# A change to a kernel

A Trainium2 kernel in Tile for eight cores. Each change is traced through the code before it is run; then its result is given, and at the end why.

## The inputs

From the reference program:

~~~python
kernel_name = 'mk_prb_d1_jaxref_r8_6e9a6e'
~~~

The reference program's inputs, by name, type and shape, before any split over the cores:

~~~text
L0_attn_x: bfloat16 [16, 256, 256]
L0_attn_wq: bfloat16 [256, 256]
L0_attn_wk: bfloat16 [256, 256]
L0_attn_wv: bfloat16 [256, 256]
L0_attn_wo: bfloat16 [256, 256]
L0_attn_fq1_w: bfloat16 [16, 16]
L0_attn_fq1_b: bfloat16 [16]
L0_attn_fq2_w: bfloat16 [16, 16]
L0_attn_fq2_b: bfloat16 [16]
L0_attn_fk1_w: bfloat16 [16, 16]
L0_attn_fk1_b: bfloat16 [16]
L0_attn_fk2_w: bfloat16 [16, 16]
L0_attn_fk2_b: bfloat16 [16]
L0_attn_norm_w: bfloat16 [16]
L0_ffn_router_w: bfloat16 [8, 256]
L0_ffn_gate_w: bfloat16 [8, 512, 256]
L0_ffn_up_w: bfloat16 [8, 512, 256]
L0_ffn_down_w: bfloat16 [8, 256, 512]
~~~

## The kernel

This version passes the check below.

~~~python
from contextlib import ExitStack
from concourse import mybir
BF = mybir.dt.bfloat16
F32 = mybir.dt.float32
ALU = mybir.AluOpType
ACTF = mybir.ActivationFunctionType
AX = mybir.AxisListType
ENG = mybir.EngineType
ALL = ("core_a", "core_b", "hbm")
GROUPS = [list(range(8))]
CAP = 128
def input_shard_spec():
    return {
        "L0_attn_x": (ALL, None, None),
        "L0_ffn_gate_w": (ALL, None, None),
        "L0_ffn_up_w": (ALL, None, None),
        "L0_ffn_down_w": (ALL, None, None),
    }
def kernel(tc, ins, outs):
    nc = tc.nc
    V, S, G, T = nc.vector, nc.scalar, nc.gpsimd, nc.tensor
    x, out = ins["L0_attn_x"], outs[0]
    with tc.sbuf_pool(name="cst", bufs=1) as cp, tc.sbuf_pool(name="rot", bufs=2) as rp, tc.psum_pool(
        name="ps", bufs=4
    ) as pp, ExitStack() as es:
        order = es.enter_context(ExitStack())
        order.enter_context(tc.manual_schedule(engines={ENG.PE, ENG.DVE, ENG.Activation, ENG.Pool}))
        def mm(shape, dt=F32):
            return pp.tile(shape, dt, name="mm", tag="mm", bufs=7)
        def sb(name, shape, dt=BF):
            return cp.tile(shape, dt, name=name)
        gw = sb("gw", [128, 4, 256])
        uw = sb("uw", [128, 4, 256])
        dw = sb("dw", [128, 2, 512])
        xs = sb("xs", [128, 4, 256])
        wn = sb("wn", [128, 4, 2, 256])
        fw = sb("fw", [16, 4, 16])
        fb = sb("fb", [16, 5])
        rw = sb("rw", [8, 256])
        nc.sync.dma_start(
            out=xs[:].rearrange("p (b s) d -> p b s d", b=2), in_=x[:, :, :].rearrange("b (s p) d -> p b s d", p=128)
        )
        S.dma_start(out=uw[:], in_=ins["L0_ffn_up_w"][0].rearrange("(a p) h -> p a h", p=128))
        nc.sync.dma_start(out=gw[:], in_=ins["L0_ffn_gate_w"][0].rearrange("(a p) h -> p a h", p=128))
        nc.sync.dma_start(out=rw[:], in_=ins["L0_ffn_router_w"][:, :])
        for i, n in enumerate(["fq1", "fq2", "fk1", "fk2"]):
            nc.sync.dma_start(out=fw[:, i, :], in_=ins[f"L0_attn_{n}_w"][:, :])
        for i, n in ((2, "wv"), (1, "wk"), (0, "wq"), (3, "wo")):
            (nc.sync if i == 3 else S).dma_start(
                out=wn[:, i], in_=ins[f"L0_attn_{n}"][:, :].rearrange("(a p) d -> p a d", p=128)
            )
        ones = sb("ones", [128, 128])
        ident = sb("ident", [128, 128])
        rep = sb("rep", [16, 128])
        bd = sb("bd", [128, 128])
        bdq = sb("bdq", [128, 128])
        cmask = sb("cmask", [128, 64])
        upper = sb("upper", [128, 128])
        em4 = sb("em4", [128, 4], F32)
        emask = sb("emask", [128, 2], F32)
        lmask = sb("lmask", [128, 8, 8], F32)
        mhalf = sb("mhalf", [128, 32], F32)
        slot = sb("slot", [128, CAP])
        V.memset(ones[:], 1.0)
        V.memset(mhalf[:], -0.5)
        V.memset(em4[:], 1.0)
        V.memset(lmask[:], 1.0)
        def asel(o, i, pat, op, base, cm):
            G.affine_select(out=o, in_=i, pattern=pat, compare_op=op, fill=0.0, base=base, channel_multiplier=cm)
        asel(ident[:], ones[:], [[1, 128]], ALU.is_equal, 0, -1)
        G.dma_start(out=dw[:], in_=ins["L0_ffn_down_w"][0].rearrange("(a p) h -> p a h", p=128))
        asel(rep[:], ones[0:16, :], [[0, 8], [1, 16]], ALU.is_equal, 0, -1)
        asel(bd[:], ones[:], [[-16, 8], [0, 16]], ALU.is_ge, 0, 1)
        asel(bd[:], bd[:], [[16, 8], [0, 16]], ALU.is_ge, 15, -1)
        asel(lmask[:], lmask[:], [[1, 8], [-1, 8]], ALU.is_gt, 0, 0)
        asel(upper[:], ones[:], [[1, 128]], ALU.is_gt, 0, -1)
        G.iota(slot[:], pattern=[[1, CAP]], base=1, channel_multiplier=0, allow_small_or_imprecise_dtypes=True)
        asel(em4[:], em4[:], [[-32, 4]], ALU.is_ge, 0, 1)
        asel(em4[:], em4[:], [[32, 4]], ALU.is_ge, 15, -1)
        G.dma_start(out=fb[:, 0:1], in_=ins["L0_attn_fq1_b"][:].unsqueeze(1))
        def late_constants():
            for i, n in enumerate(["fq2_b", "fk1_b", "fk2_b", "norm_w"]):
                G.dma_start(out=fb[:, i + 1 : i + 2], in_=ins[f"L0_attn_{n}"][:].unsqueeze(1))
            for a in range(2):
                asel(cmask[a * 64 : a * 64 + 64, :], ones[a * 64 : a * 64 + 64, 0:64], [[1, 64]], ALU.is_ge, 0, -1)
        gum = sb("gum", [128, 4, 512])
        dm = sb("dm", [128, 4, 256])
        gua = sb("gua", [128, 8, 4, 512])
        da = sb("da", [128, 8, 4, 256])
        osb = sb("osb", [128, 4, 256])
        oall = [sb(f"oall{b}", [128, 8, 512]) for b in range(4)]
        most = sb("most", [16, 1], F32)
        mosts = sb("mosts", [16, 8, 1], F32)
        def busy(n):
            ps = mm([128, 128])
            for _ in range(n):
                T.matmul(ps[:], lhsT=ones[:], rhs=ones[:], start=True, stop=True)
        st = sb("st", [128, 4, 6], F32)
        mv = sb("mv", [128, 4, 2], F32)
        rs = sb("rs", [128, 4], F32)
        nm = sb("nm", [128, 4], F32)
        nr = sb("nr", [128, 4], F32)
        xn = sb("xn", [128, 4, 256])
        xT = sb("xT", [128, 2, 512])
        xnT = sb("xnT", [128, 2, 512])
        rwT = sb("rwT", [128, 2, 8])
        sw = sb("sw", [128, 8], F32)
        lg = sb("lg", [128, 4, 8], F32)
        pr = sb("pr", [128, 4, 8], F32)
        wk = sb("wk", [128, 4, 8], F32)
        wkb = sb("wkb", [128, 4, 8])
        keep = sb("keep", [128, 4, 8])
        slots = sb("slots", [128, 4, 8])
        mx = sb("mx", [128, 4], F32)
        sm = sb("sm", [128, 4], F32)
        gt = sb("gt", [128, 4, 8, 8], F32)
        eq = sb("eq", [128, 4, 8, 8], F32)
        def transposed(dst, src, eng):
            for k in range(2):
                ps = mm([128, 512], BF)
                for t in range(4):
                    T.transpose(ps[:, t * 128 : t * 128 + 128], src[:, t, k * 128 : k * 128 + 128], ident[:])
                eng[k](dst[:, k, :], ps[:])
        busy(22)
        for t in range(4):
            V.bn_stats(st[:, t, :], xs[:, t, :])
        for t in range(4):
            V.bn_aggr(mv[:, t, :], st[:, t, :])
        V.tensor_scalar_add(rs[:], mv[:, :, 1], 1e-5)
        G.tensor_tensor(out=rs[:], in0=rs[:], in1=mhalf[:, 0:4], op=ALU.pow)
        V.tensor_scalar_mul(nm[:], mv[:, :, 0], -1.0)
        transposed(xT, xs, (S.copy, V.tensor_copy))
        for w, src in enumerate((gw, uw)):
            for k in range(2):
                ps = mm([128, 512], BF)
                for a in range(4):
                    T.transpose(ps[:, a * 128 : a * 128 + 128], src[:, a, k * 128 : k * 128 + 128], ident[:])
                (V.tensor_copy if k else S.copy)(gum[:, w * 2 + k, :], ps[:])
        for c in range(2):
            ps = mm([128, 2, 256], BF)
            for a in range(2):
                for k in range(2):
                    T.transpose(
                        ps[:, a, k * 128 : k * 128 + 128],
                        dw[:, k, (2 * c + a) * 128 : (2 * c + a) * 128 + 128],
                        ident[:],
                    )
            (V.tensor_copy if c else S.copy)(dm[:, 2 * c : 2 * c + 2, :], ps[:])
        late_constants()
        cc = es.enter_context(
            tc.collective(
                replica_groups=GROUPS, shared_outs=[gua[:], da[:], mosts[:]] + [o[:] for o in oall], sems=7
            )
        )
        def gather(dst, src, sem):
            i = cc.remote_dma_broadcast_einops(dst, src, remote_sem=sem, repeat="R p f -> S p R f")
            cc.wait_inc(sem, i, acquire=[dst])
        gather(gua[:].rearrange("p r a f -> p r (a f)"), gum[:].rearrange("p a f -> p (a f)"), cc.sems[0])
        gather(da[:].rearrange("p r a f -> p r (a f)"), dm[:].rearrange("p a f -> p (a f)"), cc.sems[1])
        vb = sb("vb", [128, 4, 16, 2, 16])
        G.memset(vb[:], 0.0)
        ps = mm([128, 2, 8], BF)
        for k in range(2):
            T.transpose(ps[:, k, :], rw[:, k * 128 : k * 128 + 128], ident[0:8, 0:8])
        V.tensor_copy(rwT[:], ps[:])
        busy(6)
        psw = mm([128, 8])
        for k in range(2):
            T.matmul(psw[:], lhsT=ones[:], rhs=rwT[:, k], start=k == 0, stop=k == 1)
        psl = mm([128, 4, 8])
        for t in range(4):
            for k in range(2):
                T.matmul(psl[:, t], lhsT=xT[:, k, t * 128 : t * 128 + 128], rhs=rwT[:, k], start=k == 0, stop=k == 1)
        V.tensor_copy(sw[:], psw[:])
        def wide(a):
            return a.unsqueeze(2).broadcast_to([128, 4, 8])
        def center():
            for t in range(4):
                V.scalar_tensor_tensor(lg[:, t], sw[:], nm[:, t : t + 1], psl[:, t], op0=ALU.mult, op1=ALU.add)
        def choose(b):
            ts = slice(2 * b, 2 * b + 2)
            p, g, q = pr[:, ts], gt[:, ts], eq[:, ts]
            pj = p.unsqueeze(2).broadcast_to([128, 2, 8, 8])
            pe = p.unsqueeze(3).broadcast_to([128, 2, 8, 8])
            lm = lmask[:].unsqueeze(1).broadcast_to([128, 2, 8, 8])
            return [
                lambda: V.tensor_tensor(out=q, in0=pj, in1=pe, op=ALU.is_equal),
                lambda: V.tensor_tensor(out=g, in0=pj, in1=pe, op=ALU.is_gt),
                lambda: V.tensor_tensor(out=q, in0=q, in1=lm, op=ALU.mult),
                lambda: V.tensor_tensor(out=g, in0=g, in1=q, op=ALU.add),
                lambda: V.tensor_tensor(out=g, in0=g, in1=pj, op=ALU.mult),
                lambda: V.tensor_reduce(out=wk[:, ts], in_=g, axis=AX.X, op=ALU.add),
                lambda: V.tensor_single_scalar(keep[:, ts], wk[:, ts], 0.9, op=ALU.is_le),
                lambda: enlist(b),
                lambda: V.tensor_tensor(out=wkb[:, ts], in0=keep[:, ts], in1=p, op=ALU.mult),
            ]
        def enlist(b):
            ps = mm([128, 2, 8])
            for t in range(2):
                T.matmul(ps[:, t], lhsT=upper[:], rhs=keep[:, 2 * b + t], start=True, stop=t == 0)
            T.matmul(ps[:, 1], lhsT=ones[:], rhs=keep[:, 2 * b], start=False, stop=True)
            ts = slice(2 * b, 2 * b + 2)
            V.scalar_tensor_tensor(slots[:, ts], ps[:], 1.0, keep[:, ts], op0=ALU.add, op1=ALU.mult)
        chain = iter(
            [
                center,
                lambda: V.tensor_tensor(out=lg[:], in0=lg[:], in1=wide(rs[:]), op=ALU.mult),
                lambda: V.tensor_reduce(out=mx[:], in_=lg[:], axis=AX.X, op=ALU.max),
                lambda: V.tensor_tensor(out=lg[:], in0=lg[:], in1=wide(mx[:]), op=ALU.subtract),
                lambda: S.activation(pr[:], lg[:], ACTF.Exp),
                lambda: V.tensor_reduce(out=sm[:], in_=pr[:], axis=AX.X, op=ALU.add),
                lambda: V.reciprocal(sm[:], sm[:]),
                lambda: V.tensor_tensor(out=pr[:], in0=pr[:], in1=wide(sm[:]), op=ALU.mult),
                *choose(0),
                *choose(1),
            ]
        )
        def router(n):
            for _ in range(n):
                next(chain)()
        frep = sb("frep", [16, 4, 8, 16])
        fbd = sb("fbd", [128, 4, 128])
        bias = sb("bias", [128, 5], F32)
        wt = sb("wt", [128, 5, 2, 256])
        wot = sb("wot", [128, 2, 256])
        q = sb("q", [128, 2, 512])
        kk = sb("kk", [128, 2, 512])
        qeo = sb("qeo", [128, 2, 2, 512])
        kt = sb("kt", [128, 4, 256])
        def fold(i):
            wi, f = ((0, 0), (0, 1), (1, 2), (1, 3), (2, None))[i]
            ps = mm([128, 2, 256])
            for k in range(2):
                for g in range(2):
                    T.matmul(
                        ps[:, k, g * 128 : g * 128 + 128],
                        lhsT=wn[:, wi, g, k * 128 : k * 128 + 128],
                        rhs=ident[:] if f is None else fbd[:, f],
                        start=True,
                        stop=True,
                    )
            S.copy(wt[:, i], ps[:])
        def project(dst, b, g):
            pa, pb = mm([128, 512]), mm([128, 512])
            for pt, i in ((pa, b), (pb, b + 1)):
                for k in range(2):
                    T.matmul(
                        pt[:],
                        lhsT=wt[:, i, k, g * 128 : g * 128 + 128],
                        rhs=xnT[:, k, :],
                        start=k == 0,
                        stop=k == 1,
                    )
            t1 = rp.tile([128, 512], BF, name="t1")
            S.activation(t1[:], pa[:], ACTF.Identity, bias=bias[:, b : b + 1])
            V.scalar_tensor_tensor(dst[:, g], pb[:], bias[:, b + 1 : b + 2], t1[:], op0=ALU.add, op1=ALU.mult)
        def values(t):
            ps = mm([128, 16, 16])
            for k in range(2):
                T.matmul(ps[:], lhsT=xnT[:, k, t * 128 : t * 128 + 128], rhs=wt[:, 4, k], start=k == 0, stop=k == 1)
            S.copy(vb[0:64, t, :, 0, :], ps[0:64])
            S.copy(vb[64:128, t, :, 1, :], ps[64:128])
        over = sb("over", [1, 1], mybir.dt.int32)
        def longest():
            ps = mm([16, 2, 8])
            for t in range(4):
                T.matmul(ps[:, t // 2], lhsT=ones[:, 0:16], rhs=keep[:, t], start=t % 2 == 0, stop=t % 2 == 1)
            V.tensor_reduce(out=most[:], in_=ps[:], axis=AX.XY, op=ALU.max)
            gather(mosts[:], most[:], cc.sems[6])
        def overflow():
            V.tensor_reduce(out=over[:], in_=mosts[0:1], axis=AX.XY, op=ALU.max)
        hot = sb("hot", [128, 4, 8, CAP])
        spread = sb("spread", [CAP, 4, 8, 128])
        xe = sb("xe", [128, 2, 8, 2, CAP])
        ws = sb("ws", [CAP, 2, 8], F32)
        def mark(ids, t):
            V.tensor_tensor(
                out=hot[:, t],
                in0=ids[:].unsqueeze(1).broadcast_to([128, 8, CAP]),
                in1=slots[:, t].unsqueeze(2).broadcast_to([128, 8, CAP]),
                op=ALU.is_equal,
            )
        def route_x(b, e):
            ps = mm([128, 2, 2, CAP])
            for d in range(2):
                for k in range(2):
                    for t in range(2):
                        T.matmul(
                            ps[:, d, k],
                            lhsT=xn[:, 2 * b + t, k * 128 : k * 128 + 128],
                            rhs=hot[:, 2 * b + t, e + d],
                            start=t == 0,
                            stop=t == 1,
                        )
            (V.tensor_copy if e % 4 == 2 else S.copy)(xe[:, b, e : e + 2], ps[:])
        def route_y(b):
            ps = mm([CAP, 8])
            for e in range(8):
                for t in range(2):
                    T.matmul(
                        ps[:, e : e + 1],
                        lhsT=hot[:, 2 * b + t, e],
                        rhs=wkb[:, 2 * b + t, e : e + 1],
                        start=t == 0,
                        stop=t == 1,
                    )
            V.tensor_copy(ws[:, b], ps[:])
            for t in range(2 * b, 2 * b + 2):
                ps = mm([CAP, 8, 128], BF)
                for e in range(8):
                    T.transpose(ps[:, e], hot[:, t, e], ident[:])
                (V.tensor_copy if t % 2 else S.copy)(spread[:, t], ps[:])
        oT = sb("oT", [128, 2, 512])
        kvs = sb("kvs", [128, 2, 2, 3, 128])
        sT = sb("sT", [128, 2, 4, 2, 2, 2, 64])
        def states(b):
            for g in range(2):
                ps = mm([128, 3, 8, 16])
                for j in range(3):
                    for i in range(j + 1):
                        t, a = 2 * b + i // 2, i % 2
                        T.matmul(
                            ps[:, j],
                            lhsT=kt[:, t, g * 128 : g * 128 + 128],
                            rhs=vb[:, t, g * 8 : g * 8 + 8, a, :],
                            start=i == 0,
                            stop=i == j,
                        )
                V.tensor_tensor(
                    out=kvs[:, b, g],
                    in0=ps[:].rearrange("p j h e -> p j (h e)"),
                    in1=bd[:].unsqueeze(1).broadcast_to([128, 3, 128]),
                    op=ALU.mult,
                )
        def scores(b, half):
            pss = {r: mm([128, 2, 2, 2, 64]) for r in (2 * half, 2 * half + 1)}
            for tt in range(2):
                for g in range(2):
                    for a in range(2):
                        c0 = (2 * b + tt) * 128 + a * 64
                        for r in pss:
                            T.matmul(
                                pss[r][a * 64 : a * 64 + 64, tt, g],
                                lhsT=kk[r * 32 : r * 32 + 32, g, c0 : c0 + 64],
                                rhs=qeo[r * 32 : r * 32 + 32, g, :, c0 : c0 + 64],
                                start=True,
                                stop=True,
                            )
            for r in pss:
                V.tensor_tensor(
                    out=sT[:, b, r].rearrange("p a b c f -> p (a b c) f"),
                    in0=pss[r][:].rearrange("p a b c f -> p (a b c) f"),
                    in1=cmask[:].unsqueeze(1).broadcast_to([128, 8, 64]),
                    op=ALU.mult,
                )
        def heads(b):
            po = mm([128, 2, 16, 16])
            for tt in range(2):
                rows = po[tt * 64 : tt * 64 + 64]
                t = 2 * b + tt
                first = True
                for a in range(2):
                    j = 2 * tt + a
                    if j == 0:
                        continue
                    for g in range(2):
                        c0 = t * 128 + a * 64
                        T.matmul(
                            rows[:, a, g * 8 : g * 8 + 8],
                            lhsT=q[:, g, c0 : c0 + 64],
                            rhs=kvs[:, b, g, j - 1],
                            start=first,
                            stop=False,
                            skip_group_check=True,
                        )
                        first = False
                for h in range(16):
                    p, par = h // 2, h % 2
                    T.matmul(
                        rows[:, :, h, :],
                        lhsT=sT[:, b, p % 4, tt, p // 4, par, :],
                        rhs=vb[:, t, h],
                        start=False,
                        stop=h == 15,
                        skip_group_check=True,
                    )
            sq = rp.tile([128, 32, 16], F32, name="sq")
            ob = rp.tile([128, 32, 16], F32, name="ob")
            ms = rp.tile([128, 32], F32, name="ms")
            on = rp.tile([128, 2, 256], BF, name="on")
            pv = po[:].rearrange("p a h e -> p (a h) e")
            S.activation(sq[:], pv, ACTF.Square, scale=0.25)
            S.copy(ob[:], pv)
            V.tensor_reduce(out=ms[:], in_=sq[:], axis=AX.X, op=ALU.add)
            V.tensor_scalar_add(ms[:], ms[:], 1e-5)
            G.tensor_tensor(out=ms[:], in0=ms[:], in1=mhalf[:], op=ALU.pow)
            G.tensor_tensor(
                out=on[:].rearrange("p a (h e) -> p (a h) e", e=16),
                in0=ob[:],
                in1=ms[:].unsqueeze(2).broadcast_to([128, 32, 16]),
                op=ALU.mult,
            )
            return on
        def turn(b, on):
            ps = mm([128, 2, 2, 128], BF)
            for k in range(2):
                for a in range(2):
                    T.transpose(ps[:, k, a], on[:, a, k * 128 : k * 128 + 128], ident[:])
            for k in range(2):
                dst = oT[:, k, b * 256 : b * 256 + 256].rearrange("p (t a c) -> p a t c", t=2, a=2)
                V.tensor_copy(dst, ps[:, k].rearrange("p a (t c) -> p a t c", t=2))
        def hidden(b, e):
            pg, pu = mm([128, 4, CAP]), mm([128, 4, CAP])
            for pt, o in ((pg, 0), (pu, 2)):
                for i in range(4):
                    for k in range(2):
                        T.matmul(
                            pt[:, i],
                            lhsT=gua[:, e, o + k, i * 128 : i * 128 + 128],
                            rhs=xe[:, b, e, k],
                            start=k == 0,
                            stop=k == 1,
                        )
            sg = rp.tile([128, 4, CAP], BF, name="sg")
            h = rp.tile([128, 4, CAP], BF, name="h", bufs=3)
            S.activation(sg[:], pg[:], ACTF.Silu)
            V.tensor_tensor(out=h[:], in0=pu[:], in1=sg[:], op=ALU.mult)
            return h
        def down(b, e, h):
            py = mm([CAP, 256])
            for i in range(4):
                T.matmul(py[:], lhsT=h[:, i], rhs=da[:, e, i], start=i == 0, stop=i == 3)
            y = rp.tile([CAP, 256], BF, name="y", bufs=3)
            S.activation(y[:], py[:], ACTF.Copy, scale=ws[:, b, e : e + 1])
            return y
        def scatter(b, e, y, acc):
            for t in range(2):
                T.matmul(
                    acc[:, t],
                    lhsT=spread[:, 2 * b + t, e],
                    rhs=y[:],
                    start=e == 0 and t == 0,
                    stop=e == 7,
                    skip_group_check=True,
                )
        def experts(b, after=()):
            acc = pp.tile([128, 2, 256], F32, name="acc", tag="acc", bufs=1)
            hs, ys = {}, {}
            for i in range(10):
                if i < 8:
                    hs[i] = hidden(b, i)
                if 0 <= i - 1 < 8:
                    ys[i - 1] = down(b, i - 1, hs[i - 1])
                if 0 <= i - 2:
                    scatter(b, i - 2, ys[i - 2], acc)
                for at, fn in after:
                    if at == i:
                        fn(acc)
            return acc
        def center_x(t):
            if t == 2:
                S.activation(xn[:, t], xs[:, t], ACTF.Identity, bias=nr[:, t : t + 1], scale=rs[:, t : t + 1])
            else:
                (G if t == 3 else V).tensor_scalar(
                    xn[:, t], xs[:, t], nm[:, t : t + 1], rs[:, t : t + 1], op0=ALU.add, op1=ALU.mult
                )
        router(1)
        V.tensor_tensor(out=nr[:], in0=nm[:], in1=rs[:], op=ALU.mult)
        router(2)
        for t in (3, 2, 0):
            center_x(t)
        router(2)
        center_x(1)
        V.tensor_copy(frep[:], fw[:].unsqueeze(2).broadcast_to([16, 4, 8, 16]))
        psf = mm([128, 4, 128])
        for i in range(4):
            T.matmul(psf[:, i], lhsT=frep[:, i].rearrange("p a b -> p (a b)"), rhs=rep[:], start=True, stop=True)
        fold(4)
        router(2)
        transposed(xnT, xn, (S.copy, V.tensor_copy))
        router(2)
        V.tensor_tensor(
            out=fbd[:, 1:4], in0=psf[:, 1:4], in1=bd[:].unsqueeze(1).broadcast_to([128, 3, 128]), op=ALU.mult
        )
        router(2)
        V.tensor_scalar_mul(bdq[:], bd[:], 0.25)
        router(1)
        V.tensor_tensor(out=fbd[:, 0], in0=psf[:, 0], in1=bdq[:], op=ALU.mult)
        fold(2)
        fold(3)
        ps = mm([128, 5])
        T.matmul(ps[:], lhsT=rep[:], rhs=fb[:], start=True, stop=True)
        router(2)
        V.tensor_copy(bias[:], ps[:])
        router(1)
        V.tensor_scalar_mul(bias[:, 0:1], bias[:, 0:1], 0.25)
        router(1)
        mark(slot, 0)
        router(1)
        mark(slot, 1)
        project(kk, 2, 0)
        project(kk, 2, 1)
        V.tensor_reduce(out=emask[:, 0:1], in_=em4[:], axis=AX.X, op=ALU.add)
        V.tensor_scalar(emask[:, 1:2], emask[:, 0:1], -1.0, 1.0, op0=ALU.mult, op1=ALU.add)
        fold(0)
        fold(1)
        for t in range(4):
            values(t)
        route_x(0, 0)
        route_x(0, 2)
        project(q, 0, 0)
        route_x(0, 4)
        route_x(0, 6)
        project(q, 0, 1)
        route_y(0)
        for g in range(2):
            for par in range(2):
                V.tensor_scalar_mul(qeo[:, g, par], q[:, g], emask[:, par : par + 1])
        for t in range(0, 4, 2):
            ps = mm([128, 2, 256], BF)
            for d in range(2):
                for g in range(2):
                    c0 = (t + d) * 128
                    T.transpose(ps[:, d, g * 128 : g * 128 + 128], kk[:, g, c0 : c0 + 128], ident[:])
            (V.tensor_copy if t else S.copy)(kt[:, t : t + 2], ps[:])
        states(0)
        def weights_o():
            ps = mm([128, 2, 256], BF)
            for k in range(2):
                for o in range(2):
                    T.transpose(ps[:, k, o * 128 : o * 128 + 128], wn[:, 3, o, k * 128 : k * 128 + 128], ident[:])
            S.activation(wot[:], ps[:], ACTF.Copy, scale=bias[:, 4:5])
        on = {}
        def attend(b):
            on[b] = heads(b)
        ov = out[:, :, :].rearrange("(r b) (s p) d -> p b r s d", r=8, p=128)
        def project_out(b, acc):
            for t in range(2):
                for k in range(2):
                    T.matmul(
                        acc[:, t],
                        lhsT=oT[:, k, (2 * b + t) * 128 : (2 * b + t) * 128 + 128],
                        rhs=wot[:, k],
                        start=False,
                        stop=False,
                        skip_group_check=True,
                    )
                T.matmul(
                    acc[:, t], lhsT=ident[:], rhs=xs[:, 2 * b + t], start=False, stop=False, skip_group_check=True
                )
        def finish(b, acc):
            V.tensor_copy(osb[:, 2 * b], acc[:, 0])
            S.copy(osb[:, 2 * b + 1], acc[:, 1])
        def send(b, o):
            gather(oall[o][:], osb[:, 2 * b : 2 * b + 2].rearrange("p t d -> p (t d)"), cc.sems[2 + o])
            for t in range(2):
                for r in range(2):
                    nc.sync.dma_start(
                        out=ov[:, b, 4 * r : 4 * r + 4, t],
                        in_=oall[o][:, 4 * r : 4 * r + 4, t * 256 : t * 256 + 256],
                    )
        acc = None
        for b in range(2):
            if b == 0:
                acc = experts(
                    0,
                    (
                        (0, lambda _: router(2)),
                        (0, lambda _: scores(0, 0)),
                        (1, lambda _: router(2)),
                        (1, lambda _: scores(0, 1)),
                        (2, lambda _: router(2)),
                        (2, lambda _: states(1)),
                        (3, lambda _: router(3)),
                        (2, lambda _: attend(0)),
                        (3, lambda _: scores(1, 0)),
                        (4, lambda _: scores(1, 1)),
                        (5, lambda _: attend(1)),
                        (5, lambda _: mark(slot, 2)),
                        (6, lambda _: mark(slot, 3)),
                        (7, lambda _: route_x(1, 0)),
                        (8, lambda _: route_x(1, 2)),
                        (4, lambda _: weights_o()),
                        (8, lambda _: turn(0, on[0])),
                        (8, lambda _: longest()),
                        (9, lambda acc: project_out(0, acc)),
                        (9, lambda _: route_y(1)),
                    ),
                )
            else:
                acc = experts(
                    1,
                    (
                        (0, lambda _: route_x(1, 4)),
                        (1, lambda _: route_x(1, 6)),
                        (2, lambda _: turn(1, on[1])),
                        (3, lambda _: overflow()),
                        (4, lambda acc: project_out(1, acc)),
                    ),
                )
            finish(b, acc)
            send(b, b)
        order.close()
        rv = nc.values_load(over[:], min_val=0, max_val=256)
        with tc.If(rv > CAP):
            for n in range(1, 2):
                rest = sb(f"rest{n}", [128, CAP])
                V.tensor_scalar_add(rest[:], slot[:], float(n * CAP))
                for b in range(2):
                    for t in range(2):
                        mark(rest, 2 * b + t)
                    for e in range(0, 8, 2):
                        route_x(b, e)
                    route_y(b)
                    acc = experts(b)
                    V.tensor_tensor(
                        out=osb[:, 2 * b : 2 * b + 2], in0=acc[:], in1=osb[:, 2 * b : 2 * b + 2], op=ALU.add
                    )
            for b in range(2):
                send(b, 2 + b)
~~~

## The check

Each version is built for the chip and then run in the instruction-level simulator with its race detector on. The run must end, and the outputs must be finite and agree with the reference within bounds. A version can fail by a data race, a semaphore race, a deadlock, NaN or inf, wrong values, a read of memory that it has not written, or a refusal by the build. The simulator fills memory that was never written with NaN and refuses most reads of bytes that still belong to an earlier tile. Tile gives a tile its slot at its first write; tiles of one tag take their slots in the order in which the code first writes them, while other ready work may be reordered; a deadlock over slots is found when the kernel is built.

## Change 1, to the kernel above

~~~diff
--- before.py
+++ after.py
@@ -146,7 +146,6 @@
                         ident[:],
                     )
             (V.tensor_copy if c else S.copy)(dm[:, 2 * c : 2 * c + 2, :], ps[:])
-        late_constants()
         cc = es.enter_context(
             tc.collective(
                 replica_groups=GROUPS, shared_outs=[gua[:], da[:], mosts[:]] + [o[:] for o in oall], sems=7
@@ -157,8 +156,6 @@
             cc.wait_inc(sem, i, acquire=[dst])
         gather(gua[:].rearrange("p r a f -> p r (a f)"), gum[:].rearrange("p a f -> p (a f)"), cc.sems[0])
         gather(da[:].rearrange("p r a f -> p r (a f)"), dm[:].rearrange("p a f -> p (a f)"), cc.sems[1])
-        vb = sb("vb", [128, 4, 16, 2, 16])
-        G.memset(vb[:], 0.0)
         ps = mm([128, 2, 8], BF)
         for k in range(2):
             T.transpose(ps[:, k, :], rw[:, k * 128 : k * 128 + 128], ident[0:8, 0:8])
@@ -430,7 +427,7 @@
             py = mm([CAP, 256])
             for i in range(4):
                 T.matmul(py[:], lhsT=h[:, i], rhs=da[:, e, i], start=i == 0, stop=i == 3)
-            y = rp.tile([CAP, 256], BF, name="y", bufs=3)
+            y = rp.tile([CAP, 256], BF, name="y", bufs=5)
             S.activation(y[:], py[:], ACTF.Copy, scale=ws[:, b, e : e + 1])
             return y
         def scatter(b, e, y, acc):
@@ -446,17 +443,21 @@
         def experts(b, after=()):
             acc = pp.tile([128, 2, 256], F32, name="acc", tag="acc", bufs=1)
             hs, ys = {}, {}
-            for i in range(10):
+            lag = 4 if after and b == 0 else 2
+            for i in range(8 + lag):
                 if i < 8:
                     hs[i] = hidden(b, i)
                 if 0 <= i - 1 < 8:
                     ys[i - 1] = down(b, i - 1, hs[i - 1])
-                if 0 <= i - 2:
-                    scatter(b, i - 2, ys[i - 2], acc)
+                if 0 <= i - lag:
+                    scatter(b, i - lag, ys[i - lag], acc)
                 for at, fn in after:
                     if at == i:
                         fn(acc)
             return acc
+        def silu_table():
+            one = sb("one", [1, 1], F32)
+            S.activation(one[:], ones[0:1, 0:1], ACTF.Silu)
         def center_x(t):
             if t == 2:
                 S.activation(xn[:, t], xs[:, t], ACTF.Identity, bias=nr[:, t : t + 1], scale=rs[:, t : t + 1])
@@ -464,66 +465,68 @@
                 (G if t == 3 else V).tensor_scalar(
                     xn[:, t], xs[:, t], nm[:, t : t + 1], rs[:, t : t + 1], op0=ALU.add, op1=ALU.mult
                 )
+        vb = sb("vb", [128, 4, 16, 2, 16])
         router(1)
         V.tensor_tensor(out=nr[:], in0=nm[:], in1=rs[:], op=ALU.mult)
-        router(2)
         for t in (3, 2, 0):
             center_x(t)
+        late_constants()
+        G.memset(vb[:], 0.0)
+        router(2)
+        V.tensor_copy(frep[:], fw[:].unsqueeze(2).broadcast_to([16, 4, 8, 16]))
         router(2)
         center_x(1)
-        V.tensor_copy(frep[:], fw[:].unsqueeze(2).broadcast_to([16, 4, 8, 16]))
         psf = mm([128, 4, 128])
         for i in range(4):
             T.matmul(psf[:, i], lhsT=frep[:, i].rearrange("p a b -> p (a b)"), rhs=rep[:], start=True, stop=True)
         fold(4)
-        router(2)
-        transposed(xnT, xn, (S.copy, V.tensor_copy))
-        router(2)
+        busy(8)
         V.tensor_tensor(
             out=fbd[:, 1:4], in0=psf[:, 1:4], in1=bd[:].unsqueeze(1).broadcast_to([128, 3, 128]), op=ALU.mult
         )
-        router(2)
+        router(1)
         V.tensor_scalar_mul(bdq[:], bd[:], 0.25)
+        router(1)
+        transposed(xnT, xn, (S.copy, V.tensor_copy))
+        silu_table()
         router(1)
         V.tensor_tensor(out=fbd[:, 0], in0=psf[:, 0], in1=bdq[:], op=ALU.mult)
         fold(2)
         fold(3)
+        router(4)
         ps = mm([128, 5])
         T.matmul(ps[:], lhsT=rep[:], rhs=fb[:], start=True, stop=True)
-        router(2)
         V.tensor_copy(bias[:], ps[:])
         router(1)
         V.tensor_scalar_mul(bias[:, 0:1], bias[:, 0:1], 0.25)
+        router(2)
+        project(kk, 2, 0)
         router(1)
         mark(slot, 0)
         router(1)
         mark(slot, 1)
-        project(kk, 2, 0)
+        values(0)
+        values(1)
         project(kk, 2, 1)
+        values(2)
+        values(3)
+        fold(0)
+        fold(1)
         V.tensor_reduce(out=emask[:, 0:1], in_=em4[:], axis=AX.X, op=ALU.add)
         V.tensor_scalar(emask[:, 1:2], emask[:, 0:1], -1.0, 1.0, op0=ALU.mult, op1=ALU.add)
-        fold(0)
-        fold(1)
-        for t in range(4):
-            values(t)
-        route_x(0, 0)
-        route_x(0, 2)
-        project(q, 0, 0)
-        route_x(0, 4)
-        route_x(0, 6)
-        project(q, 0, 1)
-        route_y(0)
-        for g in range(2):
+        def queries(g):
+            project(q, 0, g)
             for par in range(2):
                 V.tensor_scalar_mul(qeo[:, g, par], q[:, g], emask[:, par : par + 1])
-        for t in range(0, 4, 2):
+        def keys(t):
             ps = mm([128, 2, 256], BF)
             for d in range(2):
                 for g in range(2):
                     c0 = (t + d) * 128
                     T.transpose(ps[:, d, g * 128 : g * 128 + 128], kk[:, g, c0 : c0 + 128], ident[:])
             (V.tensor_copy if t else S.copy)(kt[:, t : t + 2], ps[:])
-        states(0)
+        for e in range(0, 8, 2):
+            route_x(0, e)
         def weights_o():
             ps = mm([128, 2, 256], BF)
             for k in range(2):
@@ -534,23 +537,26 @@
         def attend(b):
             on[b] = heads(b)
         ov = out[:, :, :].rearrange("(r b) (s p) d -> p b r s d", r=8, p=128)
-        def project_out(b, acc):
+        def project_out(b, acc, first):
             for t in range(2):
                 for k in range(2):
                     T.matmul(
                         acc[:, t],
                         lhsT=oT[:, k, (2 * b + t) * 128 : (2 * b + t) * 128 + 128],
                         rhs=wot[:, k],
-                        start=False,
+                        start=first and k == 0 and t == 0,
                         stop=False,
                         skip_group_check=True,
                     )
                 T.matmul(
-                    acc[:, t], lhsT=ident[:], rhs=xs[:, 2 * b + t], start=False, stop=False, skip_group_check=True
+                    acc[:, t], lhsT=ident[:], rhs=xs[:, 2 * b + t], start=False, stop=first, skip_group_check=True
                 )
-        def finish(b, acc):
-            V.tensor_copy(osb[:, 2 * b], acc[:, 0])
-            S.copy(osb[:, 2 * b + 1], acc[:, 1])
+        part = sb("part", [128, 2, 256], F32)
+        def finish_first():
+            ps = mm([128, 2, 256])
+            project_out(0, ps, True)
+            V.tensor_tensor(out=osb[:, 0:2], in0=ps[:], in1=part[:], op=ALU.add)
+            send(0, 0)
         def send(b, o):
             gather(oall[o][:], osb[:, 2 * b : 2 * b + 2].rearrange("p t d -> p (t d)"), cc.sems[2 + o])
             for t in range(2):
@@ -559,47 +565,51 @@
                         out=ov[:, b, 4 * r : 4 * r + 4, t],
                         in_=oall[o][:, 4 * r : 4 * r + 4, t * 256 : t * 256 + 256],
                     )
-        acc = None
-        for b in range(2):
-            if b == 0:
-                acc = experts(
-                    0,
-                    (
-                        (0, lambda _: router(2)),
-                        (0, lambda _: scores(0, 0)),
-                        (1, lambda _: router(2)),
-                        (1, lambda _: scores(0, 1)),
-                        (2, lambda _: router(2)),
-                        (2, lambda _: states(1)),
-                        (3, lambda _: router(3)),
-                        (2, lambda _: attend(0)),
-                        (3, lambda _: scores(1, 0)),
-                        (4, lambda _: scores(1, 1)),
-                        (5, lambda _: attend(1)),
-                        (5, lambda _: mark(slot, 2)),
-                        (6, lambda _: mark(slot, 3)),
-                        (7, lambda _: route_x(1, 0)),
-                        (8, lambda _: route_x(1, 2)),
-                        (4, lambda _: weights_o()),
-                        (8, lambda _: turn(0, on[0])),
-                        (8, lambda _: longest()),
-                        (9, lambda acc: project_out(0, acc)),
-                        (9, lambda _: route_y(1)),
-                    ),
-                )
-            else:
-                acc = experts(
-                    1,
-                    (
-                        (0, lambda _: route_x(1, 4)),
-                        (1, lambda _: route_x(1, 6)),
-                        (2, lambda _: turn(1, on[1])),
-                        (3, lambda _: overflow()),
-                        (4, lambda acc: project_out(1, acc)),
-                    ),
-                )
-            finish(b, acc)
-            send(b, b)
+        acc = experts(
+            0,
+            (
+                (0, lambda _: queries(0)),
+                (1, lambda _: queries(1)),
+                (1, lambda _: keys(0)),
+                (2, lambda _: route_y(0)),
+                (2, lambda _: keys(2)),
+                (2, lambda _: states(0)),
+                (3, lambda _: scores(0, 0)),
+                (3, lambda _: router(2)),
+                (4, lambda _: scores(0, 1)),
+                (4, lambda _: router(2)),
+                (5, lambda _: attend(0)),
+                (5, lambda _: states(1)),
+                (5, lambda _: router(3)),
+                (6, lambda _: scores(1, 0)),
+                (6, lambda _: router(2)),
+                (7, lambda _: scores(1, 1)),
+                (7, lambda _: mark(slot, 2)),
+                (8, lambda _: attend(1)),
+                (8, lambda _: mark(slot, 3)),
+                (9, lambda _: route_x(1, 0)),
+                (9, lambda _: weights_o()),
+            ),
+        )
+        S.copy(part[:], acc[:])
+        acc = experts(
+            1,
+            (
+                (0, lambda _: route_x(1, 2)),
+                (0, lambda _: route_x(1, 4)),
+                (1, lambda _: route_x(1, 6)),
+                (1, lambda _: route_y(1)),
+                (2, lambda _: turn(0, on[0])),
+                (2, lambda _: longest()),
+                (3, lambda _: finish_first()),
+                (4, lambda _: turn(1, on[1])),
+                (5, lambda acc: project_out(1, acc, False)),
+                (6, lambda _: overflow()),
+            ),
+        )
+        V.tensor_copy(osb[:, 2], acc[:, 0])
+        S.copy(osb[:, 3], acc[:, 1])
+        send(1, 1)
         order.close()
         rv = nc.values_load(over[:], min_val=0, max_val=256)
         with tc.If(rv > CAP):
~~~

### Trace

1. The diff, hunk by hunk.
- `late_constants()` leaves its place before `tc.collective`. It writes `fb[:, 1:5]` and `cmask`.
- The `vb` allocation and memset leave their place after the gathers.
- Tag `y` goes from `bufs=3` to `bufs=5`.
- `experts` gets `lag`: 4 for the first call, 2 otherwise. Only `scatter` uses it.
- `silu_table` is new, with a `[1, 1]` tile `one`.
- The preamble is reordered: `late_constants`, the memset, `frep`, `transposed(xnT, ...)`, `busy(8)`, and the router counts.
- `queries` and `keys` become functions. `route_y(0)` and `states(0)` leave the preamble.
- `project_out` gets `first`. `part` (F32, 2 KiB) and `finish_first` are new, the latter taking one `mm` bank.
- Both `experts` calls get new tuples, and `route_y(1)` moves into the second call.

2. Does the router chain still run out exactly? It has 8 + 9 + 9 = 26 entries. The preamble calls 1, 2, 2, 1, 1, 1, 4, 1, 2, 1, 1, which sum to 17 and cover the eight softmax entries and `choose(0)`. `enlist(0)` is the sixteenth, just before `mark(slot, 0)`, and `wkb` for batch 0 is the seventeenth. The first `experts` call adds 2 + 2 + 3 + 2 = 9, so the total is 26. `enlist(1)` runs at i=6 and `mark(slot, 2)` at i=7. The counts agree.

3. Are the moved constants written before use? `fb` is read by `T.matmul(ps[:], lhsT=rep[:], rhs=fb[:], ...)`, after `late_constants()`. `cmask` is read first in `scores(0, 0)` at i=3. `G.memset(vb[:], 0.0)` precedes `values(0)`. `frep` precedes the `psf` matmuls. `bdq` precedes `fbd[:, 0]`. `fbd[:, 1:4]` precedes `fold(2)` and `fold(3)`, while `fold(0)` and `fold(1)` come after `fbd[:, 0]`. All four `center_x` calls precede `transposed(xnT, xn, ...)`. Each read follows its writer.

4. `silu_table` reads `ones[0:1, 0:1]`, set by `V.memset(ones[:], 1.0)`, and writes SBUF from ScalarE. Nothing reads `one`, and the operands are ordinary SBUF tiles.

5. Could slots of `mm` (7) or `y` (5) run out? `psf` stays open across `fold(4)`, `busy(8)`, and the two tiles of `transposed`, whose readers follow at once, plus any router step without PSUM; at most a few of the seven are live. In the first `experts` call, at trip i, `down` writes y(i-1) and `scatter` then reads y(i-4). Trip 4 holds y0 to y3, trip 7 holds y3 to y6, and trip 11 reads y7. Four live tiles fit in five. `acc` has one buffer; `S.copy(part[:], acc[:])` reads it before the second `acc` is first written at i=2 of the second call. Slots suffice.

6. Is the `finish_first` accumulation right? Its `ps` is 2 x 256 x 4 = 2048 bytes, one bank. The first matmul has `start=first and k == 0 and t == 0`; the t=1 columns come later with start False. The Trainium skill's PSUM page states that a first-flagged matmul clears the bits of the whole 2 KiB bank on its quadrants and that a later unflagged one overwrites where the bit is clear. So t=1 overwrites and then accumulates. The vector add has one PSUM input, `ps`, and one SBUF input, `part`. `oT` batch 0 comes from `turn(0, on[0])` at i=2, and `wot` from `weights_o` at i=9 of the first call. This part is sound.

7. What of the attention order? `queries(0)` and `queries(1)` run at 0 and 1, `keys(0)` at 1, `keys(2)` then `states(0)` at 2, `scores(0, *)` at 3 and 4, `attend(0)` at 5. `kt[:, 2:4]` exists before `states(1)` at 5. `scores(1, *)` at 6 and 7 precede `attend(1)` at 8. Tag `on` has two slots for two live tiles. No read precedes its write here.

8. `route_y(b)` writes two things: `V.tensor_copy(ws[:, b], ps[:])` and `spread[:, t]`. Who reads each, and when? `spread` is read in `scatter`. With lag 4, the first scatter is at i=4, after `(2, lambda _: route_y(0))`, so `spread` is covered for batch 0. In the second call the first scatter is at i=2, after `(1, lambda _: route_y(1))`, so `spread` is covered there as well.

9. `ws` has a different reader: `down` has `S.activation(y[:], py[:], ACTF.Copy, scale=ws[:, b, e : e + 1])`. `down` is called under `if 0 <= i - 1 < 8`, which the lag does not change. Trips of the first call:
- i=0: `hidden(0, 0)`, then `queries(0)`.
- i=1: `hidden(0, 1)`, then `down(0, 0)`, reading `ws[:, 0, 0:1]`; then `queries(1)` and `keys(0)`.
- i=2: `hidden(0, 2)`, then `down(0, 1)`, reading `ws[:, 0, 1:2]`; only afterwards does the tuple reach `route_y(0)`.
- i=3: `down(0, 2)` is the first to read a written column.

Is there another writer of `ws`? It is made by `ws = sb("ws", [CAP, 2, 8], F32)`, has no memset, and its only writer is the copy in `route_y`. In the version before, `route_y(0)` stood in the preamble ahead of `experts`; the diff removes that line.

10. Could the schedule turn the order round? Dependencies follow code order. The read in `down(0, 0)` precedes the write, so the write is held behind the read and nothing makes the read wait. Activation and DVE are both in the `manual_schedule` set as well. The read therefore meets bytes with no producer on any schedule.

11. Is batch 1 the same? At i=1 of the second call, `down(1, 0)` runs before the tuple's `route_y(1)` and reads `ws[:, 1, 0:1]`, which `route_y(0)` does not write. That is a second such read. `down(1, 1)` at i=2 is covered.

12. The consequence: the scale operand is unwritten SBUF, filled with NaN. If nothing refused that read, `y` for experts 0 and 1 of batch 0 would become NaN and `scatter` would carry it into `acc`, `part` and `osb`. The printed lines do not show whether the unwritten read is named as such or first shows up as NaN; a tile read before its first write also has no slot yet, which the build could object to.

13. The remaining places. `longest()` at i=2 of the second call follows every `keep`, and `overflow()` at i=6 follows it. Semaphore indices are unchanged, with one gather each. SBUF grows by about 3 KiB, with room left.

14. Weighing. One fault is certain on every schedule: `down` reads `ws` before `route_y` writes it, twice for batch 0 and once for batch 1. Nothing else found competes. The forecast is failure by a read of never-written memory, with NaN in the values as the nearest alternative label.

Verdict before the run: it reads memory that it has not written, or goes out of bounds (chance of passing: 3 in 100).

### Result

The version read memory that it had not written, or went out of bounds.

~~~text
concourse.bass_interp.WorkerFailure: Worker process crashed during simulation: 1 (exit code 1), 5 (exit code 1)
Worker 1 raised RuntimeError: Attempt to read data for sbuf tensor ws_309 (id: 70) accessed memory that's uninitialized
(The other workers' errors are in this exception's `raised`, and on stderr.)
~~~

## Trying a fix

Steps 9 and 11 found it. The message's `ws_309` is `ws`, read as `scale=ws[:, b, e : e + 1]`; workers 1 and 5 are named. `route_y(0)` must precede trip 1 of the first `experts` call, and `route_y(1)` trip 1 of the second, so both belong at trip 0.

~~~diff
--- before.py
+++ after.py
@@ -572,5 +572,5 @@
                 (1, lambda _: queries(1)),
                 (1, lambda _: keys(0)),
-                (2, lambda _: route_y(0)),
+                (0, lambda _: route_y(0)),
                 (2, lambda _: keys(2)),
                 (2, lambda _: states(0)),
@@ -599,5 +599,5 @@
                 (0, lambda _: route_x(1, 4)),
                 (1, lambda _: route_x(1, 6)),
-                (1, lambda _: route_y(1)),
+                (0, lambda _: route_y(1)),
                 (2, lambda _: turn(0, on[0])),
                 (2, lambda _: longest()),
~~~

Trip 0 ends before `down(b, 0, ...)` at trip 1, so every column of `ws[:, b]` is written first. The inputs are ready: `hot` and `wkb` of batch 0 in the preamble, those of batch 1 by trip 8 of the first call. Each `route_y` takes three `mm` banks one after another, each emptied at once, and adds no tile, so seven slots should do. The remaining risk is a fault elsewhere in the reordered code that this read hid. Chance of passing: 88 in 100.

The patched version passed the check.

The run confirms that with both `route_y` calls at trip 0 the check finds nothing more; the patched version was not run on a chip. The patch cures the fault and keeps the rest of the change. It gives up the later place of the `spread` transposes, which move along although `scatter` did not need them so early. The two hunks were run together, so neither is proven alone. The printed lines show no further place to mend.

## Why change 1 failed

The rule that decides the case is the check's own: an activation's `scale` operand needs an earlier write, and outside a run-time loop a later writer in code order cannot supply it. Before the change, `route_y(0)` in the preamble and `(9, lambda _: route_y(1))` in the first call protected `down`. A chip (not run) would be harmed: nothing makes the activation wait, so leftover bytes would scale those experts' output.

The trace in hindsight. One remark in step 1 is inexact: it says that only `scatter` uses `lag`, but `for i in range(8 + lag)` uses it too, which only adds trips at the end. Step 9 decided the case and holds. Step 11 adds the second place, and the patched version covers both; its words "a second such read" miscount, since batch 0 has two such reads and this is the third. The recount agrees: 26 router entries, 17 in the preamble and 9 in the first call; four live `y` tiles in five slots; three early reads in all.

Step 12 left open whether the build would object, or NaN show first. The result settles it: the build went through and the simulator refused the read of `ws`. Step 10 rested on dependencies following code order. The patched version keeps what steps 5 to 7 examined, and it passed.

To carry over. When a software-pipelined loop's lag is raised and a producer is moved into the loop, list every buffer that producer writes and compare its trip with each reader's, since here the lag moved the reader of `spread` but not the reader of `ws`.
